# A change to a kernel

A Trainium2 kernel in raw Bass. Each change is traced through the code before it is run; then its result is given, and at the end why.

## The inputs

The reference program's inputs, by name, type and shape:

~~~text
x: float32 [6250, 256]
src: int32 [100000]
dst: int32 [100000]
edge_attr_128: float32 [100000, 128]
edge_attr_32: float32 [100000, 32]
edge_weight: float32 [100000]
L0_gnn_Wq: float32 [256, 256]
L0_gnn_bq: float32 [256]
L0_gnn_Wk: float32 [256, 256]
L0_gnn_bk: float32 [256]
L0_gnn_Wv: float32 [256, 256]
L0_gnn_bv: float32 [256]
L0_gnn_Wo: float32 [256, 256]
L0_gnn_bo: float32 [256]
L0_gnn_W1: float32 [256, 512]
L0_gnn_b1: float32 [512]
L0_gnn_W2: float32 [512, 256]
L0_gnn_b2: float32 [256]
L0_gnn_bn1_g: float32 [256]
L0_gnn_bn1_b: float32 [256]
L0_gnn_bn2_g: float32 [256]
L0_gnn_bn2_b: float32 [256]
L1_gnn_W_n2m: float32 [128, 256]
L1_gnn_b_n2m: float32 [128]
L1_gnn_W_r2m: float32 [128, 32]
L1_gnn_b_r2m: float32 [128]
L1_gnn_W_lin1: float32 [128, 128]
L1_gnn_W_lin2: float32 [128, 128]
L1_gnn_b_lin2: float32 [128]
L1_gnn_W_m2n: float32 [256, 128]
L2_gnn_Wn: float32 [256, 256]
L2_gnn_bn: float32 [256]
L2_gnn_We: float32 [256, 128]
L2_gnn_be: float32 [256]
L2_gnn_attn: float32 [1, 1, 256]
L3_gnn_W: float32 [256, 256]
L3_gnn_b: float32 [256]
~~~

## The kernel

This version passes the check below. Parts that the changes do not touch are left out, as marked.

~~~python
from contextlib import ExitStack
import numpy as np
import concourse.bass as bass
from concourse import mybir
F32 = mybir.dt.float32
BF16 = mybir.dt.bfloat16
I32 = mybir.dt.int32
ALU = mybir.AluOpType
ACT = mybir.ActivationFunctionType
AX_X = mybir.AxisListType.X
DVE_ENGINE = mybir.EngineType.DVE
PE_ENGINE = mybir.EngineType.PE
SP_ENGINE = mybir.EngineType.SP
P = 128
N_NODES, N_EDGES = 6250, 100000
D = 256
HEADS, HEAD_DIM = 8, 32
# ... lines 18 to 21 left out
N_PAD = NB * P
LAST = N_NODES - (NB - 1) * P
TILES = -(-N_EDGES // P)
GROUPS = -(-TILES // P)
E_PAD = GROUPS * P * P
G = 8
# ... lines 28 to 34 stand in the diff
BIG = 1e30
LN_EPS = BN_EPS = 1e-5
ATT0_SLOPE, ATT2_SLOPE = 0.2, 0.01
CUTOFF = 5.0
ROUNDER = 1.5 * 2.0 ** 23
ROW0 = D + HEADS
ACC_W = D + 2 * HEADS + 1
# ... lines 42 to 48 left out
for _name, _w in (("iota_k", STEPS), ("iota_n", P), ("ident", P), ("tile", GROUPS), ("p_first", 1), ("p_last", 1)):
# ... lines 50 to 72 left out
def build(nc, inp, out):
    top = ExitStack()
    with top:
        carriers = nc.alloc_semaphore("carriers")
        held = []
        def sem(name):
            held.append(nc.alloc_semaphore(name))
            return held[-1]
# ... lines 81 to 84 left out
        def sb(stack, name, shape, dt=F32):
            return stack.enter_context(nc.sbuf_tensor(name, shape, dt))
# ... lines 87 to 94 left out
        banks = top.enter_context(nc.psum_tensor("banks", [P, 8, 512], F32))
# ... lines 96 to 100 left out
        dst_loc = sb(top, "dst_loc", [P, STEPS])
        cutoff = sb(top, "cutoff", [P, STEPS])
        edge_q = sb(top, "edge_q", [P, STEPS])
# ... lines 104 to 106 left out
        same_last = sb(top, "same_last", [P, BATCHES + 1])
# ... lines 108 to 113 left out
        ones = sb(top, "ones", [P, P])
# ... lines 115 to 119 left out
        ident = const_("ident")
        iota_n = const_("iota_n")
        def node_rows(ap, b):
            return ap[bass.ds(b * P, P), :]
        st = ExitStack()
        with st:
# ... lines 126 to 147 left out
            const_in, dst_in, src_in, next_in, wgt_in, x_in = (sem(n) for n in (
                "const_in", "dst_in", "src_in", "next_in", "wgt_in", "x_in"))
            idx_dve = sem("idx_dve")
            sine_done = sem("sine_done")
            picked = sem("picked")
            key_turned = sem("key_turned")
            key_rows = sem("key_rows")
            key_out, key_back, restart_out, goes_on_in = (sem(n) for n in (
                "key_out", "key_back", "restart_out", "goes_on_in"))
            goes_on_ready, goes_on_spread = sem("goes_on_ready"), sem("goes_on_spread")
            restart_ready = sem("restart_ready")
# ... lines 159 to 305 left out
        def node_stage(tag, weights, weight_cols, load_extra, pe_mm, dve_row, act_mid, pool_extra, table, row_w, row_init, extra_alloc):
            st = ExitStack()
            with st:
# ... lines 309 to 315 left out
                steps, root_ready = sem(f"{tag}_coef_steps"), sem(f"{tag}_root")
                h_ready, turned, hT_ready, product, row_ready = (sem(f"{tag}_{n}") for n in (
                    "h_ready", "turned", "hT_ready", "product", "row_ready"))
                mid_product, mid_ready = (sem(f"{tag}_mid_product"), sem(f"{tag}_mid_ready")) if act_mid else (None, None)
                row_taken = sem(f"{tag}_row_taken") if pool_extra else None
                row_free = [sem(f"{tag}_stored{u}") for u in range(2)]
                chain = sem(f"{tag}_chain") if load_extra else None
                S = dict(w=w, h=h, hT=hT, row=row, extra=extra, product=product, row_ready=row_ready, chain=chain, mid_product=mid_product,
                         mid_ready=mid_ready, hT_ready=hT_ready, row_taken=row_taken)
                with nc.Block() as blk:
                    @blk.sync
                    def _(sp):
# ... lines 328 to 330 left out
                        def store(b, u, _):
                            sp.wait_ge(row_ready, ready(b))
                            sp.sem_inc(carriers, 1)
                            sp.dma_start(node_rows(table, b), row[:, u, :]).then_inc(row_free[u], 16)
# ... lines 335 to 345 left out
                    def _(act):
# ... lines 347 to 351 left out
                        nc.scalar.activation(work[:, 3, :], work[:, 2, :], ACT.Sqrt, bias=eps[:, 0:1]).then_inc(root_ready, 1)
                        act.wait_ge(steps, COEF_STEP)
                        def normed(b, u):
                            act.wait_ge(turned, free(b))
                            nc.scalar.activation(h[:, u, :], X[:, bass.ds(b, 1), :].squeeze(1), ACT.Relu,
                                                 bias=nbias[:, bass.ds(b, 1)], scale=rstd[:, bass.ds(b, 1)]).then_inc(h_ready, 1)
# ... lines 358 to 409 left out
        def qkv_row(dve, b, u, S):
            bias, qk = S["extra"]
            row, chain = S["row"], S["chain"]
            v = nc.vector
            v.tensor_tensor(qk[:, u, :], banks[:, 2 + 2 * u, 0:2 * D], bias[:, 0:2 * D], ALU.add).then_inc(chain, 1)
# ... lines 415 to 417 left out
            v.scalar_tensor_tensor(qk[:, u, 0:D], qk[:, u, 0:D], float(HEAD_DIM) ** -0.5, qk[:, u, D:2 * D], ALU.mult, ALU.mult).then_inc(chain, 1)
            dve.wait_ge(chain, 2 * b + 2)
            v.tensor_reduce(row[:, u, D:ROW0], qk[:, u, 0:D].rearrange("p (h c) -> p h c", h=HEADS), AX_X, ALU.add).then_inc(S["row_ready"], 1)
        def keep_scores(pool, b, u, S):
            pool.wait_ge(S["row_ready"], ready(b))
            nc.gpsimd.tensor_copy(scores[:, bass.ds(b, 1), :].squeeze(1), S["row"][:, u, D:ROW0]).then_inc(S["row_taken"], 1)
# ... lines 424 to 438 left out
        def filter_mid(act, b, u, S):
            act.wait_ge(S["mid_product"], ready(b))
            act.wait_ge(S["product"], free(b))
            nc.scalar.activation(S["extra"][:, u, :], banks[:, 2 + u, 0:P], ACT.Identity, bias=col("b_n2m")).then_inc(S["mid_ready"], 1)
# ... lines 443 to 453 left out
        def wn_row(dve, b, u, S):
            vectors, junk = S["extra"]
            row, chain = S["row"], S["chain"]
            nc.vector.tensor_tensor(row[:, u, 0:D], banks[:, 2 + u, 0:D], vectors[:, 0:D], ALU.add).then_inc(chain, 1)
            dve.wait_ge(chain, b + 1)
            nc.vector.scalar_tensor_tensor(junk[:, u, :], row[:, u, 0:D], 1.0, vectors[:, D:2 * D], ALU.mult, ALU.mult,
                                           accum_out=row[:, u, D + 1:D + 2]).then_inc(S["row_ready"], 1)
        gcn_mm = wn_mm
        def gcn_row(dve, b, u, S):
            dve.wait_ge(S["row_taken"], free(b))
            nc.vector.tensor_scalar(S["row"][:, u, :], banks[:, 2 + u, 0:D], dinv[:, bass.ds(b, 1)], None, ALU.mult).then_inc(S["row_ready"], 1)
# ... lines 465 to 471 stand in the diff
                pool.wait_ge(staged, n + 1)
                pool.sem_inc(carriers, 1)
# ... lines 474 to 485 stand in the diff
            return nc.values_load_multi_w_load_instructions(
                step_block[0:1, bass.ds(n * G, G)], engines=[engine], min_val=0, max_val=NB - 1,
                skip_runtime_bounds_check_because="clamped when they were made")[1]
        def summed(j, q):
            return (j + RING) * G + q + 1
        def sum_tile(pe, j, q, onehot, rows, summed_tile, added, width):
            pe.wait_ge(added, j * G + q + 1)
            nc.tensor.matmul(banks[:, 2 + q % 4, 0:width], onehot, rows, start=True, stop=True).then_inc(summed_tile, 1)
        def add_tile(dve, j, q, block, summed_tile, added, width):
            dve.wait_ge(summed_tile, summed(j, q))
            dve.wait_ge(added, j * G + q + 4)
            at = acc[:, bass.ds(block, 1), 0:width].squeeze(1)
            nc.vector.tensor_tensor(at, at, banks[:, 2 + q % 4, 0:width], ALU.add).then_inc(added, 1)
        def softmax_edges(tag, table, row_w, sum_w, heads):
            many = heads > 1
            slope = ATT0_SLOPE if many else ATT2_SLOPE
            GH = G * heads
            ring_w = max(row_w, sum_w)
            st = ExitStack()
            with st:
# ... lines 506 to 511 stand in the diff
                sums = sb(st, f"{tag}_sums", [P, 3, GH])
                leaky = sb(st, f"{tag}_leaky", [P, RING, 3, GH])
                power = sb(st, f"{tag}_power", [P, 2, GH])
                scale_to = sb(st, f"{tag}_scale_to", [P, heads])
                ends = sb(st, f"{tag}_ends", [P, RING, 2, heads])
# ... lines 517 to 544 stand in the diff
                            sp.wait_ge(scan_ready, free(n))
                            sp.sem_inc(carriers, 1)
                            sp.dma_start(restart[:, u, :], restart_line[bass.ds(n * SLOTS, SLOTS + 1)].partition_broadcast(heads)).then_inc(restart_in[u], 16)
                        load(0, 0)
                        with sp.Fori(0, BATCHES // 2) as i:
                            load(2 * i + 1, 1)
                            load(2 * i + 2, 0)
                        sp.wait_ge(restart_in[0], 16 * (BATCHES // 2 + 1))
# ... lines 553 to 558 stand in the diff
                                act.wait_ge(dst_scores, n)
                                nc.scalar.copy(hotT[:, 4 * g:4 * g + 4, :], banks[:, 6, :].rearrange("p (q e) -> p q e", q=4)).then_inc(hotT_ready, 1)
                        def exponent(n, u):
                            act.wait_ge(power_ready, n + 1)
                            if many:
                                to = rows[:, u, :, D:D + 2 * HEADS].rearrange("p t (c h) -> p c t h", c=2)
# ... lines 565 to 573 stand in the diff
                        exponent(0, 0)
                        with act.Fori(0, TURNS) as i:
                            for r in range(RING):
# ... lines 577 to 595 stand in the diff
                                    pe.wait_ge(hotT_ready, n * (G // 4) + q // 4 + 1)
                                last = nc.tensor.matmul(banks[:, 7, DST_AT + q * heads:DST_AT + (q + 1) * heads], hotT[:, q, :],
                                                        scores[:, bass.ds(blocks[q], 1), :].squeeze(1), start=True, stop=True)
                            last.then_inc(dst_scores, 1)
                        def turn_val(n):
                            pe.wait_ge(val_ready, n + 1)
                            for q in range(G):
                                last = nc.tensor.transpose(banks[0:heads, q // 4, (q % 4) * P:(q % 4 + 1) * P], val[:, q * heads:(q + 1) * heads], ident)
                            last.then_inc(val_turned, 1)
                        def turn_max(n):
                            pe.wait_ge(scan_ready, ready(n))
                            for q in range(G):
                                last = nc.tensor.matmul(banks[:, 7, MAX_AT + q * heads:MAX_AT + (q + 1) * heads],
# ... lines 609 to 650 stand in the diff
                        dve.sem_inc(scan_ready, 2)
                        dve.sem_inc(added, 4)
                        v.memset(maxes[:, :], 0.0).then_inc(scan_fwd, 1)
                        v.memset(leaky[:, :, :, :], 0.0)
# ... lines 655 to 675 stand in the diff
                                dve.wait_ge(dst_scores, n + 1)
                                dst = banks[:, 7, DST_AT:DST_AT + GH]
                                v.tensor_tensor(val[:, :].rearrange("p (t h) -> p t h", t=G), rows[:, u, :, D:ROW0],
                                                dst.rearrange("p (t h) -> p t h", t=G), ALU.max).then_inc(val_ready, 1)
                                v.tensor_copy(at_dst[:, :], dst).then_inc(logit_ready, 1)
                            else:
# ... lines 682 to 729 stand in the diff
                            if many:
                                num = acc[:, bass.ds(block, 1), 0:D].squeeze(1).rearrange("p (h c) -> p h c", h=HEADS)
                                den = acc[:, bass.ds(block, 1), D:D + 2 * HEADS].squeeze(1).rearrange("p (c h) -> p c h", c=2)
                                v.tensor_tensor(num, num, scale_to[:, :].unsqueeze(2).broadcast_to([P, HEADS, HEAD_DIM]), ALU.mult)
                                v.tensor_tensor(den, den, scale_to[:, :].unsqueeze(1).broadcast_to([P, 2, HEADS]), ALU.mult).then_inc(scaled, 1)
                            else:
# ... lines 736 to 768 stand in the diff
                rows = sb(st, f"{tag}_rows", [P, RING, G, width])
                stage = sb(st, f"{tag}_stage", [P, RING, G], I32)
                hot = sb(st, f"{tag}_hot", [P, RING, G, P])
                if filtered:
                    loc = sb(st, f"{tag}_loc", [P, RING, 2, G])
                    radial = sb(st, f"{tag}_radial", [P, RING, G, RADIAL])
# ... lines 775 to 783 left out
                gathered = [sem(f"{tag}_gathered{u}") for u in range(RING)]
                staged, hot_ready, summed_tile, added = (sem(f"{tag}_{n}") for n in ("staged", "hot_ready", "summed_tile", "added"))
                if filtered:
                    radial_ready = [sem(f"{tag}_radial_in{u}") for u in range(RING)]
                    edge_ready = [sem(f"{tag}_edge_in{u}") for u in range(RING)]
                    (loc_ready, radial_psum, radialT_ready, filters, filtered_rows, logits, products, w_in, attn_ready,
                     we_attn_psum, we_attn_ready) = (sem(f"{tag}_{n}") for n in (
                         "loc_ready", "radial_psum", "radialT_ready", "filters", "filtered_rows", "logits", "products", "w_in",
                         "attn_ready", "we_attn_psum", "we_attn_ready"))
# ... lines 793 to 799 stand in the diff
                            for to, name in ((wr, "w_r2m"), (br, "b_r2m"), (we, "we")):
                                sp.dma_start(to[:, :], inp[name]).then_inc(w_in, 16)
                            def load(n, u):
                                tiles = nc.values_load_multi_w_load_instructions(
                                    step_tile[0:1, bass.ds(n * G, G)], engines=[SP_ENGINE], min_val=0, max_val=TILES - 1,
                                    skip_runtime_bounds_check_because="clamped when they were made")[1]
# ... lines 806 to 813 left out
                            with sp.Fori(0, TURNS) as i:
                                for r in range(RING):
                                    load(i * RING + r + 1, (r + 1) % RING)
                            for u in range(RING):
                                sp.wait_ge(radial_ready[u], 16 * G * (TURNS + (u == 0)))
                                sp.wait_ge(edge_ready[u], 16 * G * (TURNS + (u == 0)))
                        @blk.scalar
                        def _(act):
# ... lines 822 to 827 left out
                            with act.Fori(0, TURNS) as i:
# ... lines 829 to 831 left out
                    def _(pe):
                        pe.sem_inc(summed_tile, RING * G)
# ... lines 834 to 842 left out
                        def turn_radial(n, u):
                            pe.wait_ge(radial_ready[u], arrived(n, u))
                            for g in range(2):
                                pe.wait_ge(radialT_ready, 2 * n + g)
                                nc.tensor.transpose(banks[:, 6 + g, 0:P], radial[:, u, 4 * g:4 * g + 4, :].rearrange("p q c -> p (q c)"), ident).then_inc(radial_psum, 1)
                        def make_filters(n):
                            for g in range(2):
                                pe.wait_ge(filtered_rows, 2 * n + g)
                                pe.wait_ge(radialT_ready, 2 * n + g + 1)
                                nc.tensor.matmul(banks[:, g, :], ones[0:1, :], br[:, :], start=True, stop=False)
                                nc.tensor.matmul(banks[:, g, :], radialT[:, g, :], wr[:, :], start=False, stop=True).then_inc(filters, 1)
                        def sums_of(j, u, q):
                            if q == 0:
                                if filtered:
                                    pe.wait_ge(filtered_rows, 2 * j + 2)
                                else:
                                    pe.wait_ge(gathered[u], arrived(j, u))
                                pe.wait_ge(hot_ready, j + 1)
                            sum_tile(pe, j, q, hot[:, u, q, :], rows[:, u, q, :], summed_tile, added, width)
# ... lines 862 to 864 left out
                        with pe.Fori(0, TURNS) as i:
                            for r in range(RING):
                                j, u, un = i * RING + r, r, (r + 1) % RING
                                for q in range(G // 2):
                                    sums_of(j, u, q)
                                if filtered:
                                    turn_radial(j + 1, un)
                                    make_filters(j + 1)
                                for q in range(G // 2, G):
                                    sums_of(j, u, q)
                    @blk.vector
                    def _(dve):
                        v = nc.vector
# ... lines 878 to 883 stand in the diff
                            dve.wait_ge(we_attn_psum, 1)
                            v.tensor_copy(we_attn[:, :], banks[:, 2, 0:EDGE_DIM])
                            v.tensor_copy(be_attn[:, :], banks[:, 2, EDGE_DIM:EDGE_DIM + 1]).then_inc(we_attn_ready, 1)
                            dve.wait_ge(we_attn_ready, 1)
                        def one_hot(n, u):
                            where = dst_loc[:, bass.ds(n * G, G)]
                            if not filtered:
                                v.tensor_tensor(hot[:, u, :, :], iota_n.unsqueeze(1).broadcast_to([P, G, P]),
                                                where.unsqueeze(2).broadcast_to([P, G, P]), ALU.is_equal).then_inc(hot_ready, 1)
                                return
                            v.tensor_copy(loc[:, u, 0, :], where)
                            v.tensor_copy(loc[:, u, 1, :], cutoff[:, bass.ds(n * G, G)]).then_inc(loc_ready, 1)
                            dve.wait_ge(loc_ready, n + 1)
                            for q in range(G):
                                last = v.tensor_scalar(hot[:, u, q, :], iota_n, loc[:, u, 0, q:q + 1], loc[:, u, 1, q:q + 1], ALU.is_equal, ALU.mult)
                            last.then_inc(hot_ready, 1)
                        def filter_batch(n, u):
                            dve.wait_ge(gathered[u], arrived(n, u))
                            for g in range(2):
                                dve.wait_ge(filters, 2 * n + g + 1)
                                to = rows[:, u, 4 * g:4 * g + 4, :]
                                v.tensor_tensor(to, to, banks[:, g, :].rearrange("p (q f) -> p q f", q=4), ALU.mult).then_inc(filtered_rows, 1)
                        def edge_logits(n, u):
                            dve.wait_ge(edge_ready[u], arrived(n, u))
                            v.tensor_tensor(logit_part[:, :, :], edge_in[:, u, :, :], we_attn[:, :].unsqueeze(1).broadcast_to([P, G, EDGE_DIM]), ALU.mult).then_inc(products, 1)
                            dve.wait_ge(products, n + 1)
                            v.tensor_reduce(edge_q[:, bass.ds(n * G, G)], logit_part[:, :, :], AX_X, ALU.add).then_inc(logits, 1)
                        one_hot(0, 0)
# ... lines 912 to 914 left out
                        with dve.Fori(0, TURNS) as i:
                            for r in range(RING):
                                j, u, un = i * RING + r, r, (r + 1) % RING
                                blocks = load_blocks(DVE_ENGINE, j)
                                one_hot(j + 1, un)
                                for q in range(G // 2):
                                    add_tile(dve, j, q, blocks[q], summed_tile, added, width)
                                if filtered:
                                    filter_batch(j + 1, un)
                                    edge_logits(j + 1, un)
                                for q in range(G // 2, G):
                                    add_tile(dve, j, q, blocks[q], summed_tile, added, width)
                        if filtered:
                            dve.wait_ge(logits, BATCHES + 1 + RING)
# ... lines 929 to 950 left out
        def column_root(act, whole, scaling, steps, root_ready):
            act.wait_ge(steps, BN_VAR_STEP)
            nc.scalar.activation(scaling[:, 0, :], whole[:, :, 1], ACT.Sqrt, bias=eps[:, 0:1]).then_inc(root_ready, 1)
# ... lines 954 to 963 left out
        def attention_out(RT, part, whole, scaling):
            st = ExitStack()
            with st:
# ... lines 967 to 975 left out
                w_in, steps, root = sem("ao_w_in"), sem("ao_steps"), sem("ao_root")
                values_in = [sem(f"ao_values_in{u}") for u in range(2)]
                own_part, with_sum, att_ready, turned, attT_ready, h_ready, product, kept = (sem(f"ao_{n}") for n in (
                    "own_part", "with_sum", "att_ready", "turned", "attT_ready", "h_ready", "product", "kept"))
                bn_steps, bn_root = sem("ao_bn_steps"), sem("ao_bn_root")
                DEG_STEP, LAST_STEP = 2, 6
                with nc.Block() as blk:
# ... lines 983 to 991 left out
                    def _(act):
# ... lines 993 to 996 left out
                        nc.scalar.activation(per_node[:, 2, :], degree[:, :], ACT.Sqrt, bias=ones[:, 0:1]).then_inc(root, 1)
                        def normed(b, u):
                            act.wait_ge(product, free(b))
                            nc.scalar.activation(h[:, u, :], X[:, bass.ds(b, 1), :].squeeze(1), ACT.Relu,
                                                 bias=nbias[:, bass.ds(b, 1)], scale=rstd[:, bass.ds(b, 1)]).then_inc(h_ready, 1)
# ... lines 1002 to 1012 left out
                    def _(pe):
# ... lines 1014 to 1022 left out
                        def block(b, u, more):
# ... lines 1024 to 1028 left out
                            for f in range(2):
                                to = banks[:, 2 + u, f * P:(f + 1) * P]
# ... lines 1031 to 1142 left out
        def add_layer0(RT, scaling):
            st = ExitStack()
            with st:
                normed = sb(st, "al_normed", [P, 2, 2, P])
                normed_ready, turned, updated = sem("al_normed_ready"), sem("al_turned"), sem("al_updated")
                with nc.Block() as blk:
                    @blk.scalar
                    def _(act):
                        act.sem_inc(normed_ready, 2)
                        def block(b, u, _):
                            act.wait_ge(turned, free(b))
                            for f in range(2):
                                last = nc.scalar.activation(normed[:, u, f, :], RT[:, f, bass.ds(b * P, P)], ACT.Identity,
                                                            bias=scaling[:, 1, f:f + 1], scale=scaling[:, 0, f:f + 1])
# ... lines 1157 to 1260 left out
        def gcn_out():
            st = ExitStack()
            with st:
                bias = sb(st, "gc_bias", [P, D])
# ... lines 1265 to 1321 left out
    def padded(array, rows, value=0):
# ... lines 1323 to 1364 left out
~~~

## The check

Each version is built for the chip and then run in the instruction-level simulator with its race detector on. The run must end, and the outputs must be finite and agree with the reference within bounds. A version can fail by a data race, a semaphore race, a deadlock, NaN or inf, wrong values, a read of memory that it has not written, or a refusal by the build. The simulator fills memory that was never written with NaN and refuses most reads of bytes that still belong to an earlier tile.

## Change 1, to the kernel above

~~~diff
--- before.py
+++ after.py
@@ -28,7 +28,7 @@
 RING = 4
 BATCHES = -(-(TILES + NB - 1) // G)
 TURNS = BATCHES // RING
-STEPS = (BATCHES + 2) * G
+STEPS = (BATCHES + 3) * G
 HALF = STEPS // 2
 SLOTS = G * P
 NO_NODE = 1 << 24
@@ -465,7 +465,7 @@
         def keep_own(pool, b, u, S):
             pool.wait_ge(S["row_ready"], ready(b))
             nc.gpsimd.tensor_copy(acc[:, bass.ds(b, 1), 0:D].squeeze(1), S["row"][:, u, :]).then_inc(S["row_taken"], 1)
-        def gather_batches(pool, table, width, rows, stage, staged, gathered, summed_tile):
+        def gather_batches(pool, table, width, rows, stage, staged, gathered, summed_tile, ahead):
             def gather(n, u):
                 pool.wait_ge(summed_tile, summed(n - RING, G - 1))
                 nc.gpsimd.tensor_copy(stage[:, u, :], src_idx[:, bass.ds(n * G, G)]).then_inc(staged, 1)
@@ -474,12 +474,13 @@
                 for q in range(G):
                     nc.gpsimd.indirect_dma_start(out=rows[:, u, q, 0:width], out_offset=None, in_=table,
                                                  in_offset=bass.IndirectOffsetOnAxis(ap=stage[:, u, q:q + 1], axis=0)).then_inc(gathered[u], 16)
-            gather(0, 0)
+            for n in range(ahead):
+                gather(n, n)
             with pool.Fori(0, TURNS) as i:
                 for r in range(RING):
-                    gather(i * RING + r + 1, (r + 1) % RING)
+                    gather(i * RING + r + ahead, (r + ahead) % RING)
             for u in range(RING):
-                pool.wait_ge(gathered[u], 16 * G * (TURNS + (u == 0)))
+                pool.wait_ge(gathered[u], 16 * G * (TURNS + (u < ahead)))
         def arrived(n, u):
             return (n - u) * (16 * G // RING) + 16 * G
         def load_blocks(engine, n):
@@ -506,6 +507,7 @@
                 rows = sb(st, f"{tag}_rows", [P, RING, G, ring_w])
                 stage = sb(st, f"{tag}_stage", [P, RING, G], I32)
                 hot = sb(st, f"{tag}_hot", [P, RING, G, P])
+                apart = sb(st, f"{tag}_apart", [P, G, P])
                 restart = sb(st, f"{tag}_restart", [heads, 2, SLOTS + 1], BF16)
                 maxes = sb(st, f"{tag}_maxes", [heads, SLOTS])
                 val = sb(st, f"{tag}_val", [P, GH])
@@ -517,28 +519,24 @@
                 if many:
                     hotT = sb(st, f"{tag}_hotT", [P, G, P])
                     at_dst = sb(st, f"{tag}_at_dst", [P, GH])
-                    plain = None
                 else:
                     weight = sb(st, f"{tag}_weight", [P, RING, G])
-                    plain = sb(st, f"{tag}_plain", [P, RING, 2, P])
-                    loc = sb(st, f"{tag}_loc", [P, RING, G])
+                    weighted_hot = sb(st, f"{tag}_weighted_hot", [P, 2, G, P])
                 gathered = [sem(f"{tag}_gathered{u}") for u in range(RING)]
                 restart_in = [sem(f"{tag}_restart_in{u}") for u in range(2)]
-                (staged, hot_ready, val_ready, val_turned, scan_fwd, scan_ready, max_turned, leaky_ready, power_ready, exp_ready,
+                (staged, apart_ready, hot_ready, val_ready, val_turned, scan_fwd, scan_ready, max_turned, leaky_ready, power_ready, ends_ready, exp_ready,
                  weighted, delta_ready, scale_ready, scaled, summed_tile, added, logit_ready) = (sem(f"{tag}_{n}") for n in (
-                     "staged", "hot_ready", "val_ready", "val_turned", "scan_fwd", "scan_ready", "max_turned", "leaky_ready",
-                     "power_ready", "exp_ready", "weighted", "delta_ready", "scale_ready", "scaled", "summed_tile", "added", "logit_ready"))
+                     "staged", "apart_ready", "hot_ready", "val_ready", "val_turned", "scan_fwd", "scan_ready", "max_turned", "leaky_ready",
+                     "power_ready", "ends_ready", "exp_ready", "weighted", "delta_ready", "scale_ready", "scaled", "summed_tile", "added", "logit_ready"))
                 if many:
                     hotT_psum, hotT_ready, dst_scores, sums_ready = (sem(f"{tag}_{n}") for n in (
                         "hotT_psum", "hotT_ready", "dst_scores", "sums_ready"))
-                else:
-                    loc_ready = sem(f"{tag}_loc_ready")
                 scan_psum = banks[0:heads, 0:2, :].rearrange("h b e -> h (b e)")
                 DST_AT, MAX_AT = 0, 128
                 with nc.Block() as blk:
                     @blk.gpsimd
                     def _(pool):
-                        gather_batches(pool, table, row_w, rows, stage, staged, gathered, summed_tile)
+                        gather_batches(pool, table, row_w, rows, stage, staged, gathered, summed_tile, 2)
                     @blk.sync
                     def _(sp):
                         def load(n, u):
@@ -553,6 +551,14 @@
                         sp.wait_ge(restart_in[1], 16 * (BATCHES // 2))
                     @blk.scalar
                     def _(act):
+                        def one_hot(n, u):
+                            if not isinstance(n, int) or n > 0:
+                                act.wait_ge(hot_ready, n)
+                            for q in range(G):
+                                last = nc.scalar.activation(apart[:, q, :], iota_n, ACT.Abs, bias=dst_loc[:, bass.ds(n * G + q, 1)], scale=-1.0)
+                            last.then_inc(apart_ready, 1)
+                            act.wait_ge(apart_ready, n + 1)
+                            nc.scalar.activation(hot[:, u, :, :], apart[:, :, :], ACT.Relu, bias=ones[:, 0:1], scale=-1.0).then_inc(hot_ready, 1)
                         def keep_hotT(n):
                             for g in range(G // 4):
                                 act.wait_ge(hotT_psum, n * (G // 4) + g + 1)
@@ -565,9 +571,17 @@
                                 nc.scalar.activation(to, power[:, :, :].rearrange("p c (t h) -> p c t h", t=G), ACT.Exp).then_inc(exp_ready, 1)
                             else:
                                 nc.scalar.activation(weight[:, u, :], power[:, 0, :], ACT.Exp).then_inc(exp_ready, 1)
+                                act.wait_ge(hot_ready, n + 1)
+                                act.wait_ge(exp_ready, n + 1)
+                                act.wait_ge(summed_tile, summed(n - 2, G - 1))
+                                for q in range(G):
+                                    nc.scalar.activation(weighted_hot[:, u % 2, q, :], hot[:, u, q, :], ACT.Copy, scale=weight[:, u, q:q + 1]).then_inc(weighted, 1)
                             act.wait_ge(delta_ready, n + 1)
                             act.wait_ge(scaled, n)
                             nc.scalar.activation(scale_to[:, :], banks[:, 6, 0:heads], ACT.Exp).then_inc(scale_ready, 1)
+                        for n in range(3):
+                            one_hot(n, n)
+                        act.wait_ge(hot_ready, 3)
                         if many:
                             keep_hotT(0)
                             keep_hotT(1)
@@ -577,19 +591,20 @@
                                 if many:
                                     keep_hotT(i * RING + r + 2)
                                 exponent(i * RING + r + 1, (r + 1) % RING)
+                                one_hot(i * RING + r + 3, (r + 3) % RING)
                     @blk.tensor
                     def _(pe):
                         pe.sem_inc(summed_tile, RING * G)
-                        def dst_side(n, u):
+                        def turn_hot(n, u, g):
+                            if g == 0:
+                                pe.wait_ge(hot_ready, n + 1)
+                                pe.wait_ge(scale_ready, max(n - 1, 0) if isinstance(n, int) else n - 1)
+                            pe.wait_ge(hotT_ready, n * (G // 4) + g)
+                            for q in range(4 * g, 4 * g + 4):
+                                last = nc.tensor.transpose(banks[:, 6, (q % 4) * P:(q % 4 + 1) * P], hot[:, u, q, :], ident)
+                            last.then_inc(hotT_psum, 1)
+                        def dst_side(n):
                             blocks = load_blocks(PE_ENGINE, n)
-                            pe.wait_ge(hot_ready, n + 1)
-                            for g in range(G // 4):
-                                pe.wait_ge(hotT_ready, n * (G // 4) + g)
-                                if g == 0:
-                                    pe.wait_ge(scale_ready, dst_after(n))
-                                for q in range(4 * g, 4 * g + 4):
-                                    last = nc.tensor.transpose(banks[:, 6, (q % 4) * P:(q % 4 + 1) * P], hot[:, u, q, :], ident)
-                                last.then_inc(hotT_psum, 1)
                             pe.wait_ge(logit_ready, n)
                             for q in range(G):
                                 if q % 4 == 0:
@@ -609,42 +624,48 @@
                                                         maxes[:, q * P:(q + 1) * P], ident[0:heads, 0:heads], start=True, stop=True)
                             last.then_inc(max_turned, 1)
                         def delta(n, u):
-                            pe.wait_ge(power_ready, n + 1)
+                            pe.wait_ge(hot_ready, n + 1)
+                            pe.wait_ge(ends_ready, n + 1)
                             pe.wait_ge(scale_ready, n)
-                            if many:
-                                before, first = hot[:, (u - 1) % RING, G - 1, :], hot[:, u, 0, :]
-                            else:
-                                before, first = plain[:, (u - 1) % RING, 1, :], plain[:, u, 0, :]
+                            before, first = hot[:, (u - 1) % RING, G - 1, :], hot[:, u, 0, :]
                             nc.tensor.matmul(banks[:, 6, 0:heads], before, ends[:, u, 1, :], start=True, stop=False)
                             nc.tensor.matmul(banks[:, 6, 0:heads], first, ends[:, u, 0, :], start=False, stop=True).then_inc(delta_ready, 1)
                         def sums_of(j, u, q):
-                            if q == 0:
-                                pe.wait_ge(weighted, j + 1)
-                            sum_tile(pe, j, q, hot[:, u, q, :], rows[:, u, q, 0:sum_w], summed_tile, added, sum_w)
+                            if many:
+                                if q == 0:
+                                    pe.wait_ge(weighted, j + 1)
+                                by = hot[:, u, q, :]
+                            else:
+                                pe.wait_ge(weighted, j * G + q + 1)
+                                by = weighted_hot[:, u % 2, q, :]
+                            sum_tile(pe, j, q, by, rows[:, u, q, 0:sum_w], summed_tile, added, sum_w)
                         if many:
-                            dst_after = lambda n: 0
-                            dst_side(0, 0)
-                            turn_val(0)
-                            dst_side(1, 1)
-                            dst_after = lambda n: n - 1
+                            for n in range(2):
+                                for g in range(G // 4):
+                                    turn_hot(n, n, g)
+                                dst_side(n)
+                                if n == 0:
+                                    turn_val(0)
                         else:
                             turn_val(0)
                         turn_max(0)
                         delta(0, 0)
+                        turn_val(1)
                         with pe.Fori(0, TURNS) as i:
                             for r in range(RING):
-                                j, u, un = i * RING + r, r, (r + 1) % RING
-                                turn_val(j + 1)
-                                for q in range(3):
-                                    sums_of(j, u, q)
+                                j, u, un, u2 = i * RING + r, r, (r + 1) % RING, (r + 2) % RING
+                                for g in range(G // 4):
+                                    if many:
+                                        turn_hot(j + 2, u2, g)
+                                    for q in (2 * g, 2 * g + 1):
+                                        sums_of(j, u, q)
                                 if many:
-                                    dst_side(j + 2, (r + 2) % RING)
-                                for q in range(3, 5):
-                                    sums_of(j, u, q)
+                                    dst_side(j + 2)
                                 turn_max(j + 1)
-                                for q in range(5, G):
+                                for q in range(4, G):
                                     sums_of(j, u, q)
                                 delta(j + 1, un)
+                                turn_val(j + 2)
                     @blk.vector
                     def _(dve):
                         v = nc.vector
@@ -655,21 +676,8 @@
                         v.memset(hot[:, RING - 1, :, :], 0.0)
                         if many:
                             v.memset(rows[:, :, :, ACC_W - 1:ACC_W], 1.0)
-                        else:
-                            v.memset(plain[:, RING - 1, :, :], 0.0)
                         v.memset(ends[:, :, :, :], 0.0).then_inc(leaky_ready, 1)
                         dve.wait_ge(leaky_ready, 1)
-                        def one_hot(n, u):
-                            where = dst_loc[:, bass.ds(n * G, G)]
-                            if many:
-                                v.tensor_tensor(hot[:, u, :, :], iota_n.unsqueeze(1).broadcast_to([P, G, P]),
-                                                where.unsqueeze(2).broadcast_to([P, G, P]), ALU.is_equal).then_inc(hot_ready, 1)
-                            else:
-                                v.tensor_copy(loc[:, u, :], where).then_inc(loc_ready, 1)
-                                dve.wait_ge(loc_ready, n + 1)
-                                for end, q in ((0, 0), (1, G - 1)):
-                                    last = v.tensor_scalar(plain[:, u, end, :], iota_n, loc[:, u, q:q + 1], None, ALU.is_equal)
-                                last.then_inc(hot_ready, 1)
                         def value(n, u):
                             dve.wait_ge(gathered[u], arrived(n, u))
                             if many:
@@ -682,48 +690,45 @@
                                 v.tensor_tensor(sums[:, 0, :].unsqueeze(2), rows[:, u, :, D + 1:D + 2], edge_q[:, bass.ds(n * G, G)].unsqueeze(2), ALU.add).then_inc(logit_ready, 1)
                                 dve.wait_ge(logit_ready, n + 1)
                                 v.scalar_tensor_tensor(val[:, :], sums[:, 0, :], slope, sums[:, 0, :], ALU.mult, ALU.max).then_inc(val_ready, 1)
-                        def scans(n, w):
+                        def scan_on(n, w):
                             dve.wait_ge(val_turned, n + 1)
                             dve.wait_ge(restart_in[w], (n - w) * 8 + 16)
                             dve.wait_ge(max_turned, n)
                             dve.wait_ge(scan_ready, n + 2)
                             v.tensor_tensor_scan(maxes[:, :], restart[:, w, 0:SLOTS], scan_psum, maxes[:, SLOTS - 1:SLOTS],
                                                  ALU.add, ALU.max).then_inc(scan_fwd, 1)
+                        def scan_back(n, w):
                             dve.wait_ge(scan_fwd, n + 2)
                             back = maxes[:, :][:, ::-1]
                             v.tensor_tensor_scan(back, restart[:, w, 1:SLOTS + 1][:, ::-1], back, -BIG, ALU.add, ALU.max).then_inc(scan_ready, 1)
-                        def powers(n, u):
+                        top_of = banks[:, 7, MAX_AT:MAX_AT + GH]
+                        def take_max(n, u):
                             dve.wait_ge(max_turned, n + 1)
-                            top_of = banks[:, 7, MAX_AT:MAX_AT + GH]
                             if many:
                                 dve.wait_ge(logit_ready, n + 1)
                                 v.tensor_tensor(sums[:, 0, :].rearrange("p (t h) -> p t h", t=G), rows[:, u, :, D:ROW0],
                                                 at_dst[:, :].rearrange("p (t h) -> p t h", t=G), ALU.add)
                                 v.tensor_tensor(sums[:, 1, :], at_dst[:, :], at_dst[:, :], ALU.add)
                                 v.tensor_tensor(sums[:, 2, :], top_of, at_dst[:, :], ALU.add).then_inc(sums_ready, 1)
-                                dve.wait_ge(sums_ready, n + 1)
-                                v.scalar_tensor_tensor(leaky[:, u, :, :], sums[:, :, :], slope, sums[:, :, :], ALU.mult, ALU.max).then_inc(leaky_ready, 1)
-                                dve.wait_ge(leaky_ready, n + 2)
                             else:
+                                dve.wait_ge(exp_ready, n)
+                                v.tensor_tensor(power[:, 0, :], val[:, :], top_of, ALU.subtract).then_inc(power_ready, 1)
                                 v.tensor_copy(leaky[:, u, 2, :], top_of).then_inc(leaky_ready, 1)
-                                v.tensor_tensor(power[:, 0, :], val[:, :], top_of, ALU.subtract)
-                                dve.wait_ge(leaky_ready, n + 2)
+                        def leak(n, u):
+                            dve.wait_ge(sums_ready, n + 1)
+                            v.scalar_tensor_tensor(leaky[:, u, :, :], sums[:, :, :], slope, sums[:, :, :], ALU.mult, ALU.max).then_inc(leaky_ready, 1)
+                        def powers(n, u):
+                            dve.wait_ge(leaky_ready, n + 2)
                             highest = leaky[:, u, 2, :]
+                            if many:
+                                v.tensor_tensor(power[:, :, :], leaky[:, u, 0:2, :], highest.unsqueeze(1).broadcast_to([P, 2, GH]), ALU.subtract).then_inc(power_ready, 1)
                             v.tensor_scalar(ends[:, u, 0, :], highest[:, 0:heads], same_first[:, bass.ds(n, 1)], -1.0, ALU.mult, ALU.mult)
-                            last = v.tensor_scalar(ends[:, u, 1, :], leaky[:, (u - 1) % RING, 2, GH - heads:GH], same_last[:, bass.ds(n, 1)], None, ALU.mult)
-                            if many:
-                                last = v.tensor_tensor(power[:, :, :], leaky[:, u, 0:2, :], highest.unsqueeze(1).broadcast_to([P, 2, GH]), ALU.subtract)
-                            last.then_inc(power_ready, 1)
+                            v.tensor_scalar(ends[:, u, 1, :], leaky[:, (u - 1) % RING, 2, GH - heads:GH], same_last[:, bass.ds(n, 1)], None, ALU.mult).then_inc(ends_ready, 1)
                         def weigh(n, u):
                             dve.wait_ge(exp_ready, n + 1)
-                            if many:
-                                to = rows[:, u, :, 0:D].rearrange("p t (h c) -> p t h c", h=HEADS)
-                                e = rows[:, u, :, D:ROW0].unsqueeze(3).broadcast_to([P, G, HEADS, HEAD_DIM])
-                                v.tensor_tensor(to, to, e, ALU.mult).then_inc(weighted, 1)
-                            else:
-                                for q in range(G):
-                                    last = v.tensor_scalar(hot[:, u, q, :], iota_n, loc[:, u, q:q + 1], weight[:, u, q:q + 1], ALU.is_equal, ALU.mult)
-                                last.then_inc(weighted, 1)
+                            to = rows[:, u, :, 0:D].rearrange("p t (h c) -> p t h c", h=HEADS)
+                            e = rows[:, u, :, D:ROW0].unsqueeze(3).broadcast_to([P, G, HEADS, HEAD_DIM])
+                            v.tensor_tensor(to, to, e, ALU.mult).then_inc(weighted, 1)
                         def rescale(j, block):
                             dve.wait_ge(scale_ready, j + 1)
                             dve.wait_ge(added, j * G + 4)
@@ -736,33 +741,41 @@
                                 at = acc[:, bass.ds(block, 1), 0:sum_w].squeeze(1)
                                 v.tensor_scalar(at, at, scale_to[:, 0:1], None, ALU.mult).then_inc(scaled, 1)
                             dve.wait_ge(scaled, j + 1)
-                        one_hot(0, 0)
-                        if many:
-                            one_hot(1, 1)
                         value(0, 0)
                         dve.wait_ge(scan_fwd, 1)
-                        scans(0, 0)
+                        scan_on(0, 0)
+                        scan_back(0, 0)
+                        take_max(0, 0)
+                        if many:
+                            leak(0, 0)
                         powers(0, 0)
-                        weigh(0, 0)
+                        value(1, 1)
+                        if many:
+                            weigh(0, 0)
                         with dve.Fori(0, TURNS) as i:
                             for r in range(RING):
-                                j, u, un = i * RING + r, r, (r + 1) % RING
+                                j, u, un, w = i * RING + r, r, (r + 1) % RING, (r + 1) % 2
                                 blocks = load_blocks(DVE_ENGINE, j)
-                                value(j + 1, un)
+                                def add(q):
+                                    add_tile(dve, j, q, blocks[q], summed_tile, added, sum_w)
+                                rescale(j, blocks[0])
+                                scan_on(j + 1, w)
+                                add(0)
+                                scan_back(j + 1, w)
+                                add(1)
+                                add(2)
+                                take_max(j + 1, un)
+                                add(3)
                                 if many:
-                                    one_hot(j + 2, (r + 2) % RING)
-                                else:
-                                    one_hot(j + 1, un)
-                                rescale(j, blocks[0])
-                                for q in range(3):
-                                    add_tile(dve, j, q, blocks[q], summed_tile, added, sum_w)
-                                scans(j + 1, (r + 1) % 2)
-                                for q in range(3, 6):
-                                    add_tile(dve, j, q, blocks[q], summed_tile, added, sum_w)
+                                    leak(j + 1, un)
+                                add(4)
                                 powers(j + 1, un)
-                                for q in range(6, G):
-                                    add_tile(dve, j, q, blocks[q], summed_tile, added, sum_w)
-                                weigh(j + 1, un)
+                                add(5)
+                                add(6)
+                                value(j + 2, (r + 2) % RING)
+                                add(7)
+                                if many:
+                                    weigh(j + 1, un)
         def plain_edges(tag, table, width, filtered):
             st = ExitStack()
             with st:
@@ -793,7 +806,7 @@
                 with nc.Block() as blk:
                     @blk.gpsimd
                     def _(pool):
-                        gather_batches(pool, table, width, rows, stage, staged, gathered, summed_tile)
+                        gather_batches(pool, table, width, rows, stage, staged, gathered, summed_tile, 1)
                     if filtered:
                         @blk.sync
                         def _(sp):
@@ -878,6 +891,7 @@
                         dve.sem_inc(added, 4)
                         if filtered:
                             dve.sem_inc(logits, RING)
+                            v.memset(edge_q[:, (BATCHES + 1) * G:], 0.0)
                             for k in range(2):
                                 last = v.tensor_scalar(attn[:, k, :], ones[:, :], col("attn", k), None, ALU.mult)
                             last.then_inc(attn_ready, 1)
~~~

### Trace

**Step 1. The hunks, in order.**
- `STEPS` goes from `(BATCHES + 2) * G` to `(BATCHES + 3) * G`; every `[P, STEPS]` tensor widens and `HALF` follows.
- `gather_batches` takes `ahead`: prologue, loop index and final `gathered` counts.
- Tensors: `apart` `[P, G, P]` is new; `plain` and `loc` go; `weighted_hot` `[P, 2, G, P]` arrives for one head.
- Semaphores: `apart_ready` and `ends_ready` are new, `loc_ready` goes.
- ScalarE now makes `hot`, and for one head also `weighted_hot`.
- TensorE: `dst_side` splits into `turn_hot` (bank 6) and `dst_side` (bank 7); `turn_val` (banks 0 and 1) moves to the end of a trip.
- VectorE: `one_hot` goes; `scans` and `powers` split into `scan_on`, `scan_back`, `take_max`, `leak`, `powers`; `value` runs one batch earlier.
- `plain_edges` passes `ahead` 1 and clears the tail of `edge_q`.

**Step 2. Indices.** `N_NODES` 6250 gives 49 blocks, `N_EDGES` 100000 gives 782 tiles; (782+48)/8 rounded up = 104 batches and 26 turns. `STEPS` is 856. `one_hot(i * RING + r + 3, ...)` ends at n = 106, columns 848 to 855: inside. The last gather and `value` reach n = 105, columns 840 to 847. In `edge_q`, `edge_logits` ends at n = 104, column 839. Are 840 to 847 unwritten when the one-head `value` reads them? `v.memset(edge_q[:, (BATCHES + 1) * G:], 0.0)` writes 840 to 855, so no NaN enters there. `HALF` becomes 428; its uses are left out.

**Step 3. Gathers.** `gather(n)` waits for `summed(n - 4, 7)` = 8(n+1). Values 8 and 16 lie under the initial 32, so two prologue gathers start. At n = 105 the wait is 848 against a final 32+832 = 864. Slots 0 and 1 get 27 batches each, slots 2 and 3 get 26, matching `TURNS + (u < ahead)`. Each batch adds 128 to its own slot's semaphore, and `arrived(5, 1)` is 256. Two batches in flight never share a counter.

**Step 4. Who guards `hot` and `apart`?** `one_hot(n)` waits `hot_ready` n before rewriting `apart`, so the earlier Relu has ended; `apart_ready` n+1 stands between Abs and Relu, the same-engine read that needs a wait. The value is max(0, 1 - |loc - iota|), which is 1 on equality and 0 at any other integer.

Can `one_hot(j + 3)` overwrite slot (j-1)%4 while it is read? Readers are `turn_hot(j-1)`, `sums_of(j-1)`, `delta(j-1)` and, as `before`, `delta(j)`. Just ahead on ScalarE, `exponent(j+1)` passes `act.wait_ge(delta_ready, n + 1)`, that is j+2, set by `delta(j+1)`. The Trainium skill states that matmuls start and complete in program order, so all those reads are over. For j = 0, slot 3 holds the VectorE memset, read by `delta(0)`; that delta waits `ends_ready` 1, after the memset. Every reader is covered.

**Step 5. One-head weights.** `exponent` waits `hot_ready` n+1 and `exp_ready` n+1 before the Copies. `weighted_hot[:, u % 2]` waits `summed(n - 2, 7)`: at n = 0 this is 24 under 32, at n = 2 it is 40, all of batch 0. TensorE waits `weighted` at `j * G + q + 1`, one per Copy. `power` is rewritten only after `exp_ready` n. `weight` is a per-partition fp32 scale, a pointer operand that ScalarE takes. The Trainium skill mentions special operand handling for Copy in the back end and does not say that it bars a scale; this stays a small doubt.

**Step 6. Bank 6, many heads.** `turn_hot(j+2, u2, 0)` follows `delta(j)` on TensorE; does ScalarE still read that delta? The wait `scale_ready` n-1 = j+1 means `exponent(j)` ended. Between groups, `hotT_ready` 2n+g requires the copy out. `delta(j+1)` follows `dst_side(j+2)`, whose `hotT_ready` waits reach 2n+2, and also waits `scale_ready` j+1. In the prologue the waits are 0 and no delta precedes. `keep_hotT(n)` waits `dst_scores` n before replacing `hotT`.

**Step 7. Bank 7.** A TensorE write against a VectorE read anywhere in this bank would collide even at disjoint columns. `dst_side(j+2)` waits `logit_ready` j+2, set by the last read in `value(j+1)`, itself behind `take_max(j)` in VectorE order. Could `value(j+2)` start on `dst_scores` while `turn_max(j+1)` writes? It comes after `take_max(j+1)`, which waits `max_turned` j+2. Then `dst_side(j+3)` waits for `value(j+2)`. With one head, `turn_max(j+1)` waits for `scan_back(j+1)`, issued after both reads of `top_of` in `take_max(j)`. No overlap is left.

**Step 8. Banks 0 and 1, `val`, `at_dst`.** `turn_val(j+2)` waits `val_ready` j+3; `value(j+2)` is issued after `scan_on(j+1)`, whose end `scan_back` awaits through `scan_fwd`. So the scan's bank read is finished. `val` is rewritten by `value(j+2)` only after `scan_on(j+1)` saw `val_turned` j+2. `at_dst` is last read by `take_max(j+1)`, whose end `leak(j+1)` awaits through `sums_ready` before `value(j+2)`.

**Step 9. Powers and ends.** `sums_ready` n+1 precedes `leak`; `leaky_ready` starts at 1 and n+2 precedes `powers`. With many heads, `power` is rewritten after `weigh(j)` waited `exp_ready` j+1. `delta` no longer relies on `power_ready` but on `ends_ready`, raised by the last `ends` write. Reuse of `ends` four batches later follows `max_turned`, which is beyond the old delta.

**Step 10. A cycle?** Trip j, many heads: TensorE `turn_hot(j+2)` needs `one_hot(j+2)` and `exponent(j)`, both in ScalarE's earlier trip. Sums 0 to 3 need adds of batch j-1 and `weigh(j)`. `dst_side(j+2)` needs `value(j+1)`, earlier. `turn_max(j+1)` needs `scan_back(j+1)`, after add 0 only. VectorE adds 0 to 2, whose sums precede `turn_max`, then takes the maximum; sums 4 to 7 need adds 0 to 3; `value(j+2)` needs `dst_side(j+2)`, already issued. `delta(j+1)` needs `powers(j+1)` after add 4, and `turn_val(j+2)` needs `value(j+2)` after add 6. `weigh(j+1)` needs `exp_ready`, raised before ScalarE waits on delta.

One head: `exponent(j+1)` needs batch j-1's sums only. At trip 0 `weighted` 1 comes from `exponent(0)`; at trip 103 the last values are `dst_scores` 106 and `val_ready` 106, each produced. No cycle appears.

**Step 11. Space and names.** `apart` adds 4096 bytes per partition; the one-head stage nets 4096+8192-4096-128 = 8064, though its ring rows are narrower and it lacks `hotT`. The total depends on left-out allocations. Semaphores rise by three; that total is also left out. No remaining line uses `plain`, `loc` or `loc_ready` in `softmax_edges`.

**Step 12. Forecast.** No fault was found. The riskiest access is ScalarE's write of `hot` three batches ahead, closed by `act.wait_ge(delta_ready, n + 1)` just before it. Residual risk lies in unseen uses of `STEPS`, SBUF room and the scaled Copy. The version is expected to pass.

Verdict before the run: it passes the check (chance of passing: 82 in 100).

### Result

The version passed the check.

## Why change 1 passed

A near version read memory that it had not written, or went out of bounds:

~~~text
RuntimeError: Attempt to read data for sbuf tensor edge_q (id: 13) accessed memory that's uninitialized
~~~

From that version to this one:

~~~diff
--- before.py
+++ after.py
@@ -892,4 +892,5 @@
                         if filtered:
                             dve.sem_inc(logits, RING)
+                            v.memset(edge_q[:, (BATCHES + 1) * G:], 0.0)
                             for k in range(2):
                                 last = v.tensor_scalar(attn[:, k, :], ones[:, :], col("attn", k), None, ALU.mult)
~~~

The change runs `value` one batch earlier: the last trip has j = 103 and calls `value(j + 2, ...)` with n = 105. With one head, `value` adds `edge_q[:, bass.ds(n * G, G)]`, here columns 840 to 847. `edge_logits(j + 1, un)` writes `edge_q` only up to n = 104, columns 832 to 839. Columns 840 to 847 already lay inside the old tensor of 848 columns; enlarging `STEPS` to 856 adds 848 to 855, which the last `one_hot` needs in `dst_loc`, and fills none of them.

`v.memset(edge_q[:, (BATCHES + 1) * G:], 0.0)` fills 840 to 855 and so covers the read. The near version differs by that line alone, and its message names `edge_q` as uninitialized; the reader is likely the one-head `value` at n = 105. Before the change the last `value` was n = 104, whose columns `edge_logits` wrote.

The rule comes from the stated check and the message: a VectorE read of never-written SBUF memory, as here of `edge_q`, fails. The loaded values go no further than `val` and its turn, since the last `scan_on` is n = 104; the stop is therefore about the read itself. A chip run of the near version: not run.

The other moved work is ordered by printed waits, such as `delta_ready` before `one_hot(j + 3)` and `ends_ready` before `delta`.

The trace in hindsight. The forecast was right. Step 2 decided it: it asked whether columns 840 to 847 were unwritten and closed that with the memset, which the near run confirms.

Step 4 is false in one list, "Readers are `turn_hot(j-1)`, `sums_of(j-1)`, `delta(j-1)`": with one head the `weighted_hot` Copies read `hot` in place of `sums_of(j-1)`, and `turn_hot` does not run. `sums_of(j-1)` waits for those Copies through `weighted`, so the guard named still covers them.

Step 10 is loose in its one-head paragraph. `dst_scores` exists only with many heads. The `summed_tile` wait before the Copies of `exponent(j+1)` needs no more than batch j-1's sums, but its `power_ready` wait needs `take_max(j+1)`, which comes after adds 0 to 2 of batch j; its later wait on `delta_ready` needs `delta(j+1)`, which TensorE issues after batch j's sums. Those sums need `exponent(j)`, adds up to add 3 of batch j and, for sums 4 to 7, `turn_max(j+1)`, none of which waits for `exponent(j+1)`, so no cycle follows.

Step 11 rested on left-out allocations and calls: its "rise by three" assumes one many-head and one one-head call, two plus one. The pass settles space, semaphore count and the scaled Copy for this build and simulator; the chip is not settled.

To carry over. When a change makes a loop read one batch further ahead, recount the last index of that read against the last index that each producer writes, for every tensor read; columns that lie inside the allocation are not thereby filled.
